# A change to a kernel

A Trainium2 kernel in raw Bass. Each change is traced through the code before it is run; then its result is given, and at the end why.

## The inputs

From the reference program:

~~~python
kernel_name = 'mk_audio_tower_d1_tok_audfeat256_r4_4c1b69'
~~~

The reference program's inputs, by name, type and shape:

~~~text
x: float32 [8, 4, 375]
L0_tok_W1: float32 [64, 4]
L0_tok_b1: float32 [64]
L0_tok_W2: float32 [64, 64]
L0_tok_b2: float32 [64]
L0_tok_W3: float32 [64, 4]
L0_tok_b3: float32 [64]
L0_tok_W4: float32 [64, 64]
L0_tok_b4: float32 [64]
L0_attn_edge_index: int32 [2, 16384]
L0_attn_edge_attr: float32 [16384, 3]
L0_attn_Wq: float32 [64, 64]
L0_attn_bq: float32 [64]
L0_attn_Wk: float32 [64, 64]
L0_attn_bk: float32 [64]
L0_attn_Wv: float32 [64, 64]
L0_attn_bv: float32 [64]
L0_attn_Wo: float32 [64, 64]
L0_attn_bo: float32 [64]
L0_attn_We: float32 [3, 8]
L0_attn_be: float32 [8]
L0_ffn_W_gat: float32 [64, 16]
L0_ffn_att_src: float32 [4, 4]
L0_ffn_att_dst: float32 [4, 4]
L0_ffn_b_gat: float32 [16]
L0_ffn_ln_gamma: float32 [16]
L0_ffn_ln_beta: float32 [16]
L0_ffn_W1: float32 [4, 64, 128]
L0_ffn_b1: float32 [4, 128]
L0_ffn_W2: float32 [4, 128, 64]
L0_ffn_b2: float32 [4, 64]
L0_ffn_edge_index: int32 [2, 262144]
~~~

## The kernel

This version passes the check below. Parts that the changes do not touch are left out, as marked.

~~~python
from contextlib import ExitStack
from itertools import chain
import numpy as np
import concourse.bass as bass
from concourse import mybir
F32 = mybir.dt.float32
F16 = mybir.dt.float16
BF16 = mybir.dt.bfloat16
I32 = mybir.dt.int32
ALU = mybir.AluOpType
ACT = mybir.ActivationFunctionType
AX = mybir.AxisListType.X
MAX_ALL = bass.bass_isa.ReduceOp.max
B, DIN, L, D = 8, 4, 375, 64
STEPS = 8
H, HD = 8, 8
M = B * L
P = 125
KT = L // P
NT = M // P
GH, EX = 4, 4
GF = GH * EX
HID = 2 * D
E_ATT = 16384
JA = E_ATT // 128
E_GAT = 262144
JG = E_GAT // 128
LAST = M - 1
EPS = 1e-5
NEG = -1e30
MAGIC = 12582912.0
CAP = 104
OWN_PARTS, OWN_KEEP = 8, 24
RANKS = 8
# ... lines 35 to 42 stand in the diff
GROUP = 64
PART, KEEP = 128, 24
REAL_PART, KEEP_REAL = 256, 24
N_REAL = JG // REAL_PART
REALS = N_REAL * KEEP_REAL
BELOW = M - 0.75
NOT_COUNTED = -65536.0
NPART = JG // PART
WIDE, MORE = 1024, 16
NWIDE = JG // WIDE
KEPT = NPART * KEEP + NWIDE * MORE
HOTS = KEPT // 16
LO, HI = 64, 47
HALF_IOTA = 192
FINDS = (L + 7) // 8
RES = 2 * GH + GF
Q_PART = (0, 0, 1, 0, 2, 1)
K_PART = (0, 1, 0, 2, 0, 1)
BIAS_ROW = 8 * len(Q_PART)
MAX_ROW = BIAS_ROW + 3
MAX_PARTS = 2
ONES_ROW = 3 * H
def constants():
    bf = mybir.dt.np(BF16)
    sel = np.zeros((128, 2, 3, 4, 128), np.float32)
    ext = np.zeros((128, 4, 128), np.float32)
    q_ones = np.zeros((128, 1), np.float32)
    for h in range(H):
        pair, base = h // 2, 64 * (h % 2)
        for c, (qp, kp) in enumerate(zip(Q_PART, K_PART)):
            for d in range(HD):
                sel[h * HD + d, 0, qp, pair, base + c * HD + d] = 1
                sel[64 + h * HD + d, 1, kp, pair, base + c * HD + d] = 1
        for part in range(3):
            q_ones[base + BIAS_ROW + part] = 1
            ext[64 + h * 3 + part, pair, base + BIAS_ROW + part] = 1
# ... lines 79 to 94 left out
def graph_transformer_block(nc, x, w_step, w_in, w_mix, w_c,
# ... lines 96 to 100 left out
    with ctx:
        def sb(name, shape, dt=F32):
            return ctx.enter_context(nc.sbuf_tensor(name, shape, dt))
        def sem(name):
            return ctx.enter_context(nc.semaphore(name))
# ... lines 106 to 260 left out
        over_i = sb("over_i", [1, 2], I32)
# ... lines 262 to 266 left out
        gate = sb("gate", [128, NT, EX])
# ... lines 268 to 274 left out
        yexp = view(0, 0, [NT, EX, D])
# ... lines 276 to 335 left out
        scoreT_full = sem("scoreT_full")
        max_done = sem("max_done")
        exp_done = sem("exp_done")
        negmax_ready = sem("negmax_ready")
        maxT_ready = sem("maxT_ready")
        max0_in = sem("max0_in")
        max1_in = sem("max1_in")
        gat_done = sem("gat_done")
        gat_read = sem("gat_read")
        tab_ready = sem("tab_ready")
        tab_out = sem("tab_out")
        lastrow_in = sem("lastrow_in")
        gathered = sem("gathered")
        gathered_mid = sem("gathered_mid")
        packed_in = sem("packed_in")
        extra_counted = sem("extra_counted")
        starts_done = sem("starts_done")
        lanes_ready = sem("lanes_ready")
        picks_done = sem("picks_done")
        pack_ready = sem("pack_ready")
        spread_ready = sem("spread_ready")
        spread_done = sem("spread_done")
        spread_read = sem("spread_read")
        ends_known = sem("ends_known")
        lists_ready = sem("lists_ready")
        hid_full = sem("hid_full")
        hid_ready = sem("hid_ready")
        y_full = sem("y_full")
        y_copied = sem("y_copied")
        exp_in = sem("exp_in")
        exp_out = sem("exp_out")
        res_ready = sem("res_ready")
        near_out = sem("near_out")
        middle_out = sem("middle_out")
        late_out = sem("late_out")
        ends_late = sem("ends_late")
# ... lines 372 to 378 stand in the diff
        flags_done = sem("flags_done")
        over_own = sem("over_own")
        over_ready = sem("over_ready")
        g_next = sem("g_next")
        g_raw_in = sem("g_raw_in")
        g_lists = sem("g_lists")
        g_gathered = sem("g_gathered")
        g_rows_in = sem("g_rows_in")
        g_ends_gathered = sem("g_ends_gathered")
        g_exp_in = sem("g_exp_in")
        g_exp_out = sem("g_exp_out")
        g_res = sem("g_res")
        g_res_out = sem("g_res_out")
        g_ends_in = sem("g_ends_in")
        ones_set = sem("ones_set")
        xT_ones_set = sem("xT_ones_set")
        cut = sem("cut")
        ncut = sem("ncut")
        rden_ready = sem("rden_ready")
        block = ctx.enter_context(nc.Block())
        class Own:
            def __init__(self, eng, own):
                self.eng, self.own, self.n = eng, own, 0
            def did(self, ins):
                ins.then_inc(self.own, 1)
                self.n += 1
            def settle(self):
                self.eng.wait_ge(self.own, self.n)
        def take(eng, s, n):
            eng.wait_ge(s, n)
            eng.sem_clear(s)
        def if_lists_overflowed(eng, body, at_end=None):
            eng.wait_ge(over_ready, 1)
            over = eng.value_load(over_i[0:1, 0:1], min_val=0, max_val=1)
            with eng.If(over > 0):
                with eng.Fori(0, E_GAT // GROUP) as i:
                    body(i)
                if at_end:
                    at_end()
        SOON = B - 2
# ... lines 419 to 426 stand in the diff
        N_UPPER, N_LOWER = NT - TOP, TOP
        N_CONSTS = 5
        TOK_ORDER = (0, 2, 4, 6, 1, 3, 5, 7)
        C_BANK, VAR_BANK = (0, 1, 3, 4), (5, 2, 5, 2)
        N_WEIGHTS = 11
        FIRST = [("qk", 0, 0), ("q0", 0, 0), ("k0", 0, 0), ("score", 0, 0), ("score", 1, 0), ("q1", 0, 0), ("k1", 0, 0),
                 ("score", 2, 0), ("q2", 0, 0), ("k2", 0, 0), ("score", 3, 0), ("q3", 0, 0), ("k3", 0, 0), ("score", 4, 0),
                 ("cut0", 0, 0), ("qk", 0, 1), ("v", 0, 0), ("rows0", 0, 0), ("rows1", 0, 0), ("score", 5, 0), ("max0", 0, 0), ("q0", 0, 1), ("k0", 0, 1),
                 ("score", 6, 0), ("q1", 0, 1), ("k1", 0, 1), ("score", 7, 0), ("q2", 0, 1), ("k2", 0, 1),
                 ("cut1", 0, 0), ("q3", 0, 1), ("k3", 0, 1), ("rows2", 0, 0), ("rows3", 0, 0)]
        ASIDE = [[("pv0", -1), ("qk", 2)], [("max1", 0), ("norm1", -1)], [("q0", 2), ("k0", 2)], [("cut0", 1), ("onT", -1), ("v", 1)],
                 [("pv1", 0), ("out", -1)], [("max0", 1), ("q1", 2), ("k1", 2)], [("norm0", 0), ("q2", 2), ("k2", 2)],
                 [("cut1", 1), ("q3", 2), ("k3", 2)]]
        row_at = []
        PRIVATE = ("score", "step", "cut0", "cut1", "extra")
        MADE_BY = {"norm0": "pv1", "norm1": "pv0", "onT": "norm1", "out": "onT"}
        def order(ahead, behind=1):
            seq = []
            for k in range(H):
                aside = [(kind, k, off) for kind, off in ASIDE[k]]
                extra = [("extra", k, 0)]
                seq.append(("step", k, 0))
                seq += extra + aside if k in (0, H // 2) else aside + extra
            if not ahead:
                seq += [("pv0", H, 0), ("norm1", H, 0), ("onT", H, 0), ("out", H, 0)]
            return [step for step in seq if -behind <= step[2] <= ahead]
        row_at += [[kind for kind, _, _ in FIRST if kind not in PRIVATE].index(f"rows{q}") for q in range(B // 2)]
        def shared(seq):
            return sum(kind not in PRIVATE for kind, _, _ in seq)
        N_FIRST, N_ZERO, N_TURN = shared(FIRST), shared(order(2, 0)), shared(order(2))
        N_SIX = N_FIRST + N_ZERO + (B - 3) * N_TURN
        N_SEVEN = N_SIX + shared(order(1))
        N_SHARED = N_SEVEN + shared(order(0))
        def freed(half, i):
            return (odd_free if i % 2 else even_free), half + i // 2 + 1
# ... lines 462 to 465 left out
        def bc(ap, axis, shape):
            return ap.unsqueeze(axis).to_broadcast(shape)
# ... lines 468 to 483 left out
        def _(sp):
# ... lines 485 to 517 left out
            part_out(0, NEAR, near_out)
            sp.wait_ge(res_ready, 2)
            part_out(NEAR, SPLIT, middle_out)
# ... lines 521 to 525 left out
            part_out(SPLIT, CAP, late_out)
# ... lines 527 to 534 left out
            for half, t in enumerate((UPPER, LOWER)):
                sp.wait_ge(out_ready, half + 1)
# ... lines 537 to 539 left out
        def _(pool):
# ... lines 541 to 547 left out
                        out=attr[0:P, k, :], out_offset=None, in_=att_attr,
                        in_offset=bass.IndirectOffsetOnAxis(ap=last_i[0:P, k:k + 1], axis=0)).then_inc(attr_in, 16)
            def constant_rows():
                pool.memset(xb[D:D + 1, :, :], 1.0).then_inc(ones_set, 1)
                pool.wait_ge(ones_set, 1)
                pool.memset(onT[D:D + 1, :], 1.0).then_inc(ones_set, 1)
                pool.wait_ge(ones_set, 2)
                pool.memset(vv[:, :, :, :], 0.0).then_inc(ones_set, 1)
            pool.wait_ge(xT_ones_set, 1)
            pool.wait_ge(edges_in, 32)
            pool.tensor_scalar(f_below, dst_i, -1.0, BELOW, ALU.mult, ALU.add).then_inc(counts_keyed, 1)
            pool.tensor_scalar(f_count, src_i, float(LAST), NOT_COUNTED, ALU.is_lt, ALU.mult).then_inc(counts_keyed, 1)
            pool.wait_ge(counts_keyed, 2)
            pool.tensor_tensor(f_count, f_count, f_below, ALU.add).then_inc(counts_keyed, 1)
            pool.wait_ge(counts_keyed, 3)
            gather_attributes()
            pool.wait_ge(keys_done, 1)
            constant_rows()
            pool.wait_ge(slots_ready, 1)
            pool.wait_ge(exchange_zeroed, 16)
            for c in range(CAP):
                pool.indirect_dma_start(
                    out=exchange, out_offset=bass.IndirectOffsetOnAxis(ap=slot_i[:, c:c + 1], axis=0),
                    in_=lane_list[:, c:c + 1], in_offset=None,
                    bounds_check=P * SLOTS - 1, oob_is_err=False).then_inc(scattered, 16)
            pool.wait_ge(scattered, 16 * CAP)
            pool.dma_start(own_tab[0:P, :], exchange.rearrange("(p s) a -> p (s a)", p=P)).then_inc(table_in, 16)
            def gather_rows(first, end, done):
                for c in range(first, end):
                    pool.indirect_dma_start(
                        out=got[:, c, :], out_offset=None, in_=node_rows,
                        in_offset=bass.IndirectOffsetOnAxis(ap=src_idx[:, c:c + 1], axis=0)).then_inc(done, 16)
            def gather_ends(first, end, done, table=edge_rows, idx=end_idx):
                for t in range(first, end):
                    pool.indirect_dma_start(
                        out=ends[:, t, :], out_offset=None, in_=table,
# ... lines 584 to 596 stand in the diff
            gather_ends(TOP, NT, ends_in, part_rows[0:P * NEAR, :], part_idx)
            pool.wait_ge(middle_out, 16)
            gather_ends(MID, TOP, ends_late, part_rows[0:P * SPLIT, :], part_idx)
            pool.wait_ge(late_out, 16)
            gather_ends(0, MID, ends_late, part_rows, part_idx)
            def landed(done, n, tell):
                pool.wait_ge(done, 16 * n)
                pool.dma_reset(range(done.num, done.num + 1))
                pool.sem_clear(done)
                pool.sem_inc(tell, 1)
            def group_rows(i):
                take(pool, g_lists, 1)
                gather_rows(0, GROUP, g_gathered)
                landed(g_gathered, GROUP, g_rows_in)
                take(pool, g_res_out, 16)
# ... lines 612 to 628 stand in the diff
                rows = slice(32 * (b // 2), 32 * (b // 2) + n)
                return rows, tok_x[rows, b, :]
            def add_input(b, stop):
                rows, x_rows = ones_and_x(b, 6)
                return pe.matmul(ps[:, b, 0:L], win[rows, :], x_rows, start=True, stop=stop)
            def turned(b, r):
                return b % 4 > 1 and r % 2 == 1
            def quarter(b, r, way):
                at = 64 * (way ^ turned(b, r - 1))
                to = 64 * (way ^ turned(b, r))
                return pe.matmul(ps[to:to + 64, b, 0:L], wstep[at:at + 64, at:at + 64],
                                 state[at:at + 64, b, 2 * way:2 * way + L], start=False, stop=True)
            pe.wait_ge(tok_in, 80)
            for b in TOK_ORDER:
                add_input(b, True).then_inc(tok_sum, 1)
            pe.wait_ge(state_zeroed, 1)
            pe.wait_ge(step_in, 16)
            for r in range(1, STEPS):
                for four in (0, 4):
                    for j in range(four, four + 4):
                        pe.wait_ge(tok_state, (r - 1) * B + (j + 1))
                        add_input(TOK_ORDER[j], False)
                    for j in (four, four + 2):
                        one, two = TOK_ORDER[j:j + 2]
                        for way in range(2):
                            for b in (one, two):
                                mm = quarter(b, r, way)
                                if way:
                                    mm.then_inc(tok_sum, 1)
            pe.wait_ge(mix_in, 80)
            pe.wait_ge(tok_state, STEPS * B)
            pe.wait_ge(vals_ready, 1)
            for k in range(KT):
                mm = pe.transpose(ps[0:P, 7, k * 128:(k + 1) * 128], last_val[:, k * P:(k + 1) * P], eye[:, :])
            mm.then_inc(last_turned, 1)
            def mixed(b):
# ... lines 665 to 705 left out
            def pass_through(kind, par, half, i, b, made):
# ... lines 707 to 714 left out
                elif kind == "v":
# ... lines 716 to 718 left out
                elif kind in ("q0", "q1", "q2", "q3"):
# ... lines 720 to 731 left out
                elif kind in ("max0", "max1"):
# ... lines 733 to 738 left out
                elif kind in ("pv0", "pv1"):
# ... lines 740 to 745 left out
                elif kind in ("norm0", "norm1"):
# ... lines 747 to 749 left out
                elif kind in ("rows0", "rows1", "rows2", "rows3"):
                    for k in range(KT):
                        mm = pe.transpose(misc[0:P, k * 128:(k + 1) * 128], hT[:, int(kind[4]), k * P:(k + 1) * P], eye[:, :])
                elif kind == "onT":
# ... lines 754 to 756 left out
                elif kind == "out":
# ... lines 758 to 772 left out
            for kind, k, off in FIRST[1:]:
# ... lines 774 to 786 left out
                elif kind not in PRIVATE:
# ... lines 788 to 790 left out
            def turn(b, par, half, i, ahead, behind=1):
                made = {}
                for kind, k, off in order(ahead, behind):
# ... lines 794 to 811 left out
                    elif kind not in PRIVATE:
# ... lines 813 to 879 left out
            for n in range(ROUNDS):
                if n == SPREAD + 1:
# ... lines 882 to 885 left out
                if n == SPREAD + 1:
# ... lines 887 to 899 left out
        def _(act):
# ... lines 901 to 935 left out
            def passed(kind, par, half, i, b):
# ... lines 937 to 943 left out
                elif kind == "v":
# ... lines 945 to 948 left out
                elif kind in ("q0", "q1", "q2", "q3"):
# ... lines 950 to 952 left out
                elif kind in ("k0", "k1", "k2", "k3"):
                    act.wait_ge(misc_full, 2 * half + (i + 1))
                    act.activation(kst[:, par, int(kind[1]), :], ps[:, bank, 0:L], ACT.Copy).then_inc(free, 1)
                elif kind in ("max0", "max1"):
# ... lines 957 to 961 left out
                elif kind in ("pv0", "pv1"):
                    act.wait_ge(misc_full, 2 * half + (i + 1))
                    act.activation(oT[:, 1 if kind == "pv0" else 0, :], ps[:, bank, 0:L], ACT.Copy).then_inc(free, 1)
                elif kind in ("rows0", "rows1", "rows2", "rows3"):
# ... lines 966 to 971 left out
                elif kind == "onT":
# ... lines 973 to 995 left out
            def turn(b, par, half, i, ahead, behind=1):
                for kind, k, off in order(ahead, behind):
# ... lines 998 to 1012 left out
                    elif kind not in PRIVATE:
# ... lines 1014 to 1023 left out
            for q in range(1, B // 2):
                columns_in(q)
            def exponentials(n, out_, in_):
                act.wait_ge(exp_in, n)
                act.activation(out_, in_, ACT.Exp).then_inc(exp_out, 1)
            for n in range(ROUNDS):
                _, e, _ = round_of(n)
                act.wait_ge(hid_full, n + 1)
                act.wait_ge(y_full, n + 1)
                act.activation(hid[:, n % SLOTS_OF_HID, :], ps[:, n % SLOTS_OF_HID, 0:L], ACT.Gelu,
                               bias=b1s[:, e:e + 1]).then_inc(hid_ready, 1)
                for k, (at, c0, c1) in enumerate(((NEAR_EXP, 0, NEAR), (MID_EXP, NEAR, SPLIT), (LATE_EXP, SPLIT, CAP))):
                    if n == at:
                        exponentials(k + 1, expo[0:P, :, c0:c1, :], expo[0:P, :, c0:c1, :])
            def group_exponentials(i):
                take(act, g_exp_in, 1)
                act.activation(expo[0:P, :, :, :], expo[0:P, :, :, :], ACT.Exp).then_inc(g_exp_out, 1)
                take(act, g_exp_in, 1)
                act.activation(wts[0:P, 0:2, :, :], wts[0:P, 0:2, :, :], ACT.Exp).then_inc(g_exp_out, 1)
            def other_weights():
                act.activation(wts[0:P, 1:3, :, :], wts[0:P, 1:3, :, :], ACT.Exp).then_inc(g_exp_out, 1)
            def other_weights_again():
                take(act, g_exp_in, 1)
                other_weights()
            exponentials(4, wts[0:P, 1:3, :, :], wts[0:P, 1:3, :, :])
            if_lists_overflowed(act, group_exponentials, other_weights_again)
            def deviation(k, t):
                act.wait_ge(var_ready, 3 + k)
                act.activation(stat[0:P, 3, t], stat[0:P, 0, t], ACT.Sqrt, scale=1.0 / GF, bias=eps[0:P, 0:1]).then_inc(std_ready, 1)
            def weigh(t, first, end):
                n = t.stop - t.start
                for i in range(first, end):
                    e, j = i // n, t.start + i % n
                    act.activation(yexp[0:P, j, e, :], yexp[0:P, j, e, :], ACT.Copy, scale=gate[0:P, j, e:e + 1]).then_inc(act_weighed, 1)
            exponentials(5, wts[0:P, 0:2, UPPER, :], wts[0:P, 0:2, UPPER, :])
# ... lines 1059 to 1070 stand in the diff
        def _(v):
            own = Own(v, vec)
            did, settle = own.did, own.settle
            did(v.memset(state[:, :, 0:1], 0.0))
            v.memset(state[:, :, L + 1:L + 2], 0.0).then_inc(state_zeroed, 1)
            did(v.memset(eps[:, :], EPS))
            did(v.memset(flags[:, :], 0.0))
            did(v.memset(ones_of[:, :], 1.0))
            did(v.memset(biasT[:, :], 1.0))
            did(v.memset(adst_e[:, :, :], 0.0))
            for idx in (src_idx, end_idx, part_idx):
                did(v.memset(idx[:, :], 0))
            v.wait_ge(tgt_in, 80)
            for k in range(2):
                did(v.tensor_copy(search[:, k, 0:JA], tgt_i[:, :]))
            did(v.tensor_scalar(own_row[:, :], part[:, :], float(JA) / RANKS, float(JA), ALU.mult, ALU.add))
            did(v.tensor_scalar(lane_no[:, :], part[:, :], 1.0 / RANKS, None, ALU.mult))
            for k in range(PACKS):
                did(v.tensor_scalar(place_no[:, k:k + 1], part[:, :], 1.0 / RANKS, 128.0 * k - NOWHERE, ALU.mult, ALU.add))
            settle()
            for g in range(FINDS):
                k, n = divmod(8 * g, HALF_IOTA)
                did(v.max_index(found[:, 8 * g:8 * g + 8], iota[:, 8 * g:8 * g + 8], search[:, k, 0:JA + n + 8]))
            settle()
            did(v.tensor_scalar(edge_no[:, :], found[:, :], -1.0, own_row[:, 0:1], ALU.mult, ALU.add))
            settle()
            v.scalar_tensor_tensor(out=last_val[:, :], in0=found[:, :], scalar=float(JA), in1=edge_no[:, :],
                                   op0=ALU.is_lt, op1=ALU.mult).then_inc(vals_ready, 1)
            v.wait_ge(edges_in, 32)
            def edge_keys(src, dst, key, own_tile, tile, tmp):
                did(v.tensor_scalar(tmp, dst, 1.0 / P, 0.504 - 1.0, ALU.mult, ALU.add))
                settle()
                did(v.tensor_scalar(tile, tmp, MAGIC, -MAGIC, ALU.add, ALU.add))
                settle()
                did(v.tensor_scalar(tmp, tile, float(2 ** TILE_BITS * P - 1), -1.0, ALU.mult, ALU.add))
                settle()
# ... lines 1107 to 1359 left out
            def nearer_ends():
                at = s1[0:P, :, 0]
                did(v.tensor_scalar(over_cols[0:P, 3:4], part[0:P, :], float(NEAR) / RANKS, None, ALU.mult))
                did(v.tensor_scalar(over_cols[0:P, 4:5], part[0:P, :], float(SPLIT - 2 * NEAR) / RANKS, float((P - 1) * NEAR), ALU.mult, ALU.add))
                did(v.tensor_scalar(over_cols[0:P, 5:6], part[0:P, :], float(EXTRA + NEAR - SPLIT) / RANKS, float((P - 1) * (SPLIT - NEAR)),
                                    ALU.mult, ALU.add))
                did(v.tensor_scalar(at[:, TOP:NT], endf[0:P, 1, TOP:NT], float(NEAR - 1), None, ALU.min))
                did(v.tensor_scalar(at[:, MID:TOP], endf[0:P, 1, MID:TOP], float(SPLIT - 1), None, ALU.min))
                did(v.tensor_copy(at[:, 0:MID], endf[0:P, 1, 0:MID]))
                did(v.tensor_scalar(over_cols[0:P, 0:1], endf[0:P, 0, 0:1], -float(SPLIT), 0.0, ALU.add, ALU.max))
                did(v.tensor_copy(picks[0:P, 0:EXTRA], src_idx[0:P, SPLIT:CAP]))
# ... lines 1371 to 1374 left out
                did(v.tensor_scalar(in_middle, at, float(NEAR), over_cols[0:P, 4:5], ALU.is_ge, ALU.mult))
                did(v.tensor_scalar(in_last, at, float(SPLIT), over_cols[0:P, 5:6], ALU.is_ge, ALU.mult))
# ... lines 1377 to 1380 left out
                did(v.tensor_scalar(flags[0:P, 0:1], endf[0:P, 0, TOP:TOP + 1], float(NEAR), None, ALU.is_gt))
                did(v.tensor_scalar(flags[0:P, 1:2], endf[0:P, 0, MID:MID + 1], float(SPLIT), None, ALU.is_gt))
# ... lines 1383 to 1416 left out
            def spread_rows():
                v.wait_ge(packed_in, 16 * PACKS)
                wide4 = [128, PACKS, EXTRA, GF + GH]
                v.tensor_tensor(spread[:, :, :, :], bc(packed[:, :, :], 2, wide4), bc(col_hot[:, :, :], 3, wide4),
                                ALU.mult).then_inc(spread_ready, 1)
            def spread_in():
                v.wait_ge(spread_done, 1)
                half = EXTRA // 2
                for j in range(2):
                    did(v.tensor_copy(got[0:P, SPLIT + j * half:SPLIT + (j + 1) * half, :],
                                      ps[0:P, 4 + j, 192:192 + half * (GF + GH)].rearrange("p (c f) -> p c f", f=GF + GH)))
                settle()
                v.sem_inc(spread_read, 1)
# ... lines 1430 to 1444 left out
            def passed(kind, par, half, i, b):
# ... lines 1446 to 1448 left out
                elif kind in ("norm0", "norm1"):
# ... lines 1450 to 1457 left out
                elif kind == "out":
# ... lines 1459 to 1469 left out
            for kind, k, off in FIRST:
# ... lines 1471 to 1473 left out
                elif kind in ("cut0", "cut1"):
# ... lines 1475 to 1499 left out
            def turn(b, par, half, i, ahead, behind=1):
                for kind, k, off in order(ahead, behind):
                    if kind == "step" and ahead:
                        maxima((b + 1) * H + k, k + 1 - 2 * (k % 2), 0)
                    elif kind in ("cut0", "cut1"):
                        cut_maxima(int(kind[3]), b + off)
                    elif kind == "extra":
# ... lines 1507 to 1510 left out
                    elif kind not in PRIVATE:
# ... lines 1512 to 1560 left out
            def expert_output(n):
                q, e, w = round_of(n)
                v.wait_ge(y_full, n + SLOTS_OF_HID + 1)
                v.tensor_tensor(yexp[0:P, 2 * KT * q:2 * KT * (q + 1), e, :].rearrange("p (j w) d -> p w j d", w=2)[:, w],
# ... lines 1565 to 1625 left out
                decay, weight = expo[0:P, 0, c, :], expo[0:P, 1, c, :]
                did(v.tensor_tensor(by_head(msg[0:P, c, :]), by_head(got[0:P, c, 0:GF]), bc(weight, 3, [P, n, GH, EX]), ALU.mult))
                for g in range(GH):
                    did(v.tensor_tensor_scan(res[0:P, c, GH + g], decay[:, :, g], weight[:, :, g],
                                             so_far(res[0:P, :, GH + g], 0.0), ALU.mult, ALU.add))
                settle()
                yield
                for f in range(GF):
                    if f == GF // 2:
                        yield
                    did(v.tensor_tensor_scan(res[0:P, c, 2 * GH + f], decay[:, :, f // EX], msg[0:P, c, f],
                                             so_far(res[0:P, :, 2 * GH + f], 0.0), ALU.mult, ALU.add))
                settle()
            def ask_exp(n):
                v.sem_inc(exp_in, 1)
                v.wait_ge(exp_out, n)
            def part_sums(k, done, n, c0, c1):
                v.wait_ge(done, n)
                for step, _ in enumerate(edge_sums(c0, c1, lambda: v.wait_ge(exp_out, k))):
                    if step == 0:
                        settle()
                        v.sem_inc(exp_in, 1)
                    yield
                v.sem_inc(res_ready, 1)
            near = part_sums(1, gathered, 16 * NEAR, 0, NEAR)
            middle = part_sums(2, gathered_mid, 16 * (SPLIT - NEAR), NEAR, SPLIT)
            late = part_sums(3, spread_read, 1, SPLIT, CAP)
            targets = NT // 2
            segment_ends()
            nearer_ends()
            hot_group(0)
            lanes_of_places()
            sources_of_places()
            v.wait_ge(flags_done, 1)
            v.tensor_reduce(flag_row[0:1, 0:1], ps[0:1, 5, 0:128], AX, ALU.max).then_inc(over_own, 1)
            v.wait_ge(over_own, 1)
# ... lines 1662 to 1685 stand in the diff
                    v.tensor_copy(clampT[0:2 * HI, :], ps[0:2 * HI, 7, 0:2 * LO]).then_inc(counts_sunk, 1)
                elif n == FOLD + 1:
                    v.wait_ge(counts_folded, 1)
                    v.tensor_copy(counts[:, :], ps[0:HI, 7, 256:256 + LO]).then_inc(counts_ready, 1)
            for work in (middle, late):
                for _ in work:
                    pass
            v.wait_ge(counts_turned, 1)
            did(v.tensor_copy(clamped[0:P, :], ps[0:P, 7, 320:320 + NT]))
            settle()
            clamped_scores()
            other_sums(lambda: ask_exp(4))
            did(v.tensor_reduce(beta[0:P, :], vecs[0:P, 4, :].rearrange("p (h e) -> p e h", h=GH), AX, ALU.add))
            did(v.tensor_copy(wins[0:P, :, :], bc(iota[0:P, 0:EX], 1, [P, NT, EX])))
            settle()
            did(v.tensor_scalar(beta[0:P, :], beta[0:P, :], 1.0 / GH, None, ALU.mult))
            v.wait_ge(ends_in, 16 * (NT - TOP))
            settle()
            def ask_group_exp():
                settle()
                v.sem_inc(g_exp_in, 1)
                take(v, g_exp_out, 1)
            r4 = [P, NT, GH]
            def group_sums(i):
                v.sem_clear(vec)
                own.n = 0
                v.sem_inc(g_next, 1)
                take(v, g_raw_in, 32)
                raw = [lane_tmp[0:P, k, 0:GROUP] for k in range(4)]
                key, tmp = own_tab[0:P, 0:GROUP], own_tab[0:P, GROUP:2 * GROUP]
                edge_keys(raw_i[0:P, 0, :], raw_i[0:P, 1, :], key, raw[0], raw[1], tmp)
                settle()
                did(v.scalar_tensor_tensor(out=tmp, in0=raw_i[0:P, 0, :], scalar=float(LAST), in1=key,
                                           op0=ALU.is_ge, op1=ALU.mult))
                settle()
                did(v.tensor_tensor(key, key, tmp, ALU.subtract))
# ... lines 1722 to 1743 left out
                for c in range(0, GROUP, 8):
                    did(v.max(own_list[0:P, c:c + 8], key))
                    settle()
                    did(v.match_replace(key, own_list[0:P, c:c + 8], key, -1.0))
                    settle()
                decode()
                membership()
                segment_ends()
                settle()
                v.sem_inc(g_lists, 1)
                target_scores(0, NT)
                take(v, g_rows_in, 1)
                for _ in edge_sums(0, CAP, ask_group_exp):
                    pass
                v.sem_inc(g_res, 1)
                take(v, g_ends_in, 1)
                g_real, g_max = gsq[0:P, :, 0:GH], gsq[0:P, :, GH:2 * GH]
                did(v.tensor_scalar(endf[0:P, 1, :], has_real[0:P, :], -1.0, -NEG, ALU.add, ALU.mult))
                settle()
                did(v.tensor_tensor(g_real, ends[0:P, :, 0:GH], bc(endf[0:P, 1, :], 2, r4), ALU.add))
                settle()
                did(v.tensor_tensor(g_max, g_real, acc[0:P, :, 0:GH], ALU.max))
                settle()
                did(v.tensor_tensor(wts[0:P, 0, :, :], acc[0:P, :, 0:GH], g_max, ALU.subtract))
                did(v.tensor_tensor(wts[0:P, 1, :, :], g_real, g_max, ALU.subtract))
                settle()
                did(v.tensor_copy(acc[0:P, :, 0:GH], g_max))
                ask_group_exp()
                did(v.tensor_tensor(wts[0:P, 1, :, :], wts[0:P, 1, :, :], bc(has_real[0:P, :], 2, r4), ALU.mult))
                settle()
                for part_, k in ((acc, 0), (ends, 1)):
                    did(v.tensor_tensor(part_[0:P, :, GH:2 * GH], part_[0:P, :, GH:2 * GH], wts[0:P, k, :, :], ALU.mult))
                    did(v.tensor_tensor(by_head(part_[0:P, :, 2 * GH:RES]), by_head(part_[0:P, :, 2 * GH:RES]),
                                        bc(wts[0:P, k, :, :], 3, [P, NT, GH, EX]), ALU.mult))
                settle()
# ... lines 1779 to 1786 stand in the diff
                did(v.memset(clamped[0:P, :], 0.0))
                settle()
                did(v.memset(acc[0:P, :, 0:GH], NEG))
                settle()
                with v.Fori(0, E_GAT // GROUP) as i:
                    group_sums(i)
                v.sem_clear(vec)
                own.n = 0
                did(v.tensor_copy(ends[0:P, :, :], acc[0:P, :, :]))
                did(v.memset(has_real[0:P, :], 1.0))
                settle()
                clamped_scores()
                other_sums(ask_group_exp)
                v.sem_inc(vec, counted - own.n)
            own.n = counted
            def finish(k, t):
                n = t.stop - t.start
                some4, some16, some44 = [P, n, GH], [P, n, GF], [P, n, GH, EX]
                real, top, other = e_real[:, t, :], e_clamp[:, t, :], mask[:, t, :]
                did(v.tensor_tensor(real, ends[0:P, t, 0:GH], bc(endf[0:P, 1, t], 2, some4), ALU.add))
                settle()
                did(v.tensor_tensor(top, other, real, ALU.max))
                settle()
                for m, e_ in enumerate((real, other)):
                    did(v.tensor_tensor(wts[0:P, m, t, :], e_, top, ALU.subtract))
                settle()
                v.sem_inc(exp_in, 1)
                v.wait_ge(exp_out, 5 + 2 * k)
                did(v.tensor_tensor(real, ends[0:P, t, GH:2 * GH], wts[0:P, 0, t, :], ALU.mult))
                did(v.tensor_tensor(other_den[0:P, t, :], other_den[0:P, t, :], wts[0:P, 1, t, :], ALU.mult))
                did(v.tensor_tensor(by_head(gnum[0:P, t, :]), by_head(ends[0:P, t, 2 * GH:RES]), bc(wts[0:P, 0, t, :], 3, some44), ALU.mult))
                settle()
                did(v.scalar_tensor_tensor(out=real, in0=real, scalar=1e-16, in1=other_den[0:P, t, :], op0=ALU.add, op1=ALU.add))
                did(v.tensor_tensor(by_head(gprod[0:P, t, :]), by_head(other_num[0:P, t, :]), bc(wts[0:P, 1, t, :], 3, some44), ALU.mult))
                settle()
# ... lines 1822 to 1834 left out
                settle()
                v.tensor_reduce(stat[0:P, 0, t], gsq[0:P, t, :], AX, ALU.add).then_inc(var_ready, 1)
                did(v.tensor_tensor(gprod[0:P, t, :], gnum[0:P, t, :], bc(vecs[0:P, 3, :], 1, some16), ALU.mult))
                settle()
                did(v.tensor_reduce(s1[0:P, t, :], gprod[0:P, t, :].rearrange("p t (h e) -> p t e h", h=GH), AX, ALU.add))
                v.wait_ge(std_ready, 3 + k)
                did(v.reciprocal(stat[0:P, 1, t], stat[0:P, 3, t]))
                settle()
                sc = s2[0:P, t, :]
                did(v.tensor_tensor(s1[0:P, t, :], s1[0:P, t, :], bc(stat[0:P, 1, t], 2, some4), ALU.mult))
                settle()
                did(v.scalar_tensor_tensor(out=sc, in0=s1[0:P, t, :], scalar=1.0 / GH, in1=bc(beta[0:P, :], 1, some4),
                                           op0=ALU.mult, op1=ALU.add))
                settle()
                did(v.tensor_reduce(stat[0:P, 0, t], sc, AX, ALU.max))
                settle()
                v.tensor_tensor(gate[0:P, t, :], sc, bc(stat[0:P, 0, t], 2, some4), ALU.subtract).then_inc(exp_in, 1)
                for d in range(1, EX):
                    did(v.tensor_tensor(pairs_won[0:P, d - 1, t, 0:EX - d], sc[:, :, 0:EX - d], sc[:, :, d:EX], ALU.is_ge))
                for d in range(1, EX):
                    won = pairs_won[0:P, d - 1, t, 0:EX - d]
                    settle()
                    did(v.tensor_tensor(wins[0:P, t, 0:EX - d], wins[0:P, t, 0:EX - d], won, ALU.add))
                    settle()
                    did(v.tensor_tensor(wins[0:P, t, d:EX], wins[0:P, t, d:EX], won, ALU.subtract))
                settle()
                did(v.tensor_scalar(s3[0:P, t, :], wins[0:P, t, :], 2.0, None, ALU.is_ge))
                settle()
                v.wait_ge(exp_out, 6 + 2 * k)
                did(v.tensor_tensor(gate[0:P, t, :], gate[0:P, t, :], s3[0:P, t, :], ALU.mult))
                settle()
                did(v.tensor_reduce(stat[0:P, 0, t], gate[0:P, t, :], AX, ALU.add))
                settle()
                did(v.reciprocal(stat[0:P, 1, t], stat[0:P, 0, t]))
                settle()
                v.tensor_tensor(gate[0:P, t, :], gate[0:P, t, :], bc(stat[0:P, 1, t], 2, some4), ALU.mult).then_inc(gates_ready, 1)
# ... lines 1871 to 1897 stand in the diff
            L0_attn_edge_index, L0_attn_edge_attr, L0_attn_Wq, L0_attn_bq, L0_attn_Wk, L0_attn_bk, L0_attn_Wv,
            L0_attn_bv, L0_attn_Wo, L0_attn_bo, L0_attn_We, L0_attn_be, L0_ffn_W_gat, L0_ffn_att_src,
            L0_ffn_att_dst, L0_ffn_b_gat, L0_ffn_ln_gamma, L0_ffn_ln_beta, L0_ffn_W1, L0_ffn_b1, L0_ffn_W2,
            L0_ffn_b2, L0_ffn_edge_index):
    cat = np.concatenate
    z = np.zeros((D, D), np.float32)
    step = cat([cat([L0_tok_W2.T, z], 1), cat([z, L0_tok_W2.T], 1)], 0)
    one_half = cat([L0_tok_W1.T, L0_tok_b1[None], L0_tok_b2[None]], 0)
    wv = np.zeros((D + 1, H, HD + 1), np.float32)
    wv[:D, :, :HD] = L0_attn_Wv.reshape(D, H, HD)
    wv[D, :, :HD] = L0_attn_bv.reshape(H, HD)
    wv[D, :, HD] = 1
    w_in, w_c = np.zeros((128, 2 * D), np.float32), np.zeros((128, D), np.float32)
    for q in range(B // 2):
        w_in[32 * q:32 * q + 6] = cat([one_half, one_half], 1)
        w_c[32 * q:32 * q + 7] = cat([L0_tok_W3.T, L0_tok_b3[None], L0_tok_b4[None], L0_tok_b4[None]], 0)
    w1 = cat([L0_ffn_W1, L0_ffn_W1], 1)
    return {
        "x": cat([x, np.ones((B, 3, L), np.float32)], 1),
        "w_step": step,
        "w_in": w_in,
        "w_mix": cat([L0_tok_W4.T, L0_tok_W4.T], 0),
        "w_c": w_c,
        "att_tgt": L0_attn_edge_index[1].reshape(128, JA)[:, ::-1],
        "att_attr": L0_attn_edge_attr,
        "w_qk": cat([cat([L0_attn_Wq, L0_attn_bq[None]], 0), cat([L0_attn_Wk, L0_attn_bk[None]], 0)], 1),
        "w_v": wv.reshape(D + 1, (HD + 1) * H),
        "w_o": cat([L0_attn_Wo, L0_attn_bo[None]], 0),
        "w_e": cat([L0_attn_We, L0_attn_be[None]], 0),
        "w_gat": cat([cat([L0_ffn_W_gat, z[:, :GF]], 1), cat([z[:, :GF], L0_ffn_W_gat], 1)], 0),
        "att_vec": np.stack([L0_ffn_att_src.reshape(-1), L0_ffn_att_dst.reshape(-1), L0_ffn_b_gat,
                             L0_ffn_ln_gamma, L0_ffn_ln_beta]),
        "w1": np.transpose(w1, (1, 0, 2)),
        "b1": L0_ffn_b1.T,
        "b2": L0_ffn_b2[None],
        "w2": np.transpose(L0_ffn_W2, (1, 0, 2)),
# ... lines 1934 to 1951 left out
~~~

## The check

Each version is built for the chip and then run in the instruction-level simulator with its race detector on. The run must end, and the outputs must be finite and agree with the reference within bounds. A version can fail by a data race, a semaphore race, a deadlock, NaN or inf, wrong values, a read of memory that it has not written, or a refusal by the build. The simulator fills memory that was never written with NaN and refuses most reads of bytes that still belong to an earlier tile.

## Change 1, to the kernel above

~~~diff
--- before.py
+++ after.py
@@ -35,8 +35,8 @@
 SLOTS = 128 * RANKS
 SRC_BITS, TILE_BITS = 12, 5
 SKIP = float(P * SLOTS + 72000)
-NEAR, SPLIT = 60, 76
-TOP, MID = 11, 7
+NEAR, SPLIT = 56, 76
+TOP, MID = 12, 7
 EXTRA = CAP - SPLIT
 PACKS = 2
 NOWHERE = 1000.0
@@ -372,7 +372,6 @@
         ends_in = sem("ends_in")
         gates_ready = sem("gates_ready")
         act_weighed = sem("act_weighed")
-        pool_weighed = sem("pool_weighed")
         out_ready = sem("out_ready")
         out_done = sem("out_done")
         flags_ready = sem("flags_ready")
@@ -419,8 +418,8 @@
         ROUNDS_AHEAD = 3
         PIECES = {2: (2, 0, 0, 1, 2, 0, 1, 0), 1: (1, 0, 1, 1, 3, 1, 1, 0), 0: (3, 3, 3, 3, 3, 3, 3, 3)}
         ROUNDS = B * EX
-        SPREAD = 21
-        NEAR_EXP, MID_EXP, LATE_EXP = SPREAD + 4, SPREAD + 8, SPREAD + 10
+        NEAR_AT, SPREAD, MID_AT, LATE_AT = 17, 20, 24, 28
+        NEAR_EXP, MID_EXP, LATE_EXP = NEAR_AT + 4, MID_AT + 4, 30
         FOLD = 27
         SLOTS_OF_HID = 4
         UPPER, LOWER = slice(TOP, NT), slice(0, TOP)
@@ -584,13 +583,12 @@
                         in_offset=bass.IndirectOffsetOnAxis(ap=idx[:, t:t + 1], axis=0)).then_inc(done, 16)
             pool.wait_ge(lists_ready, 1)
             pool.wait_ge(tab_out, 16)
-            gather_rows(0, NEAR - 4, gathered)
+            gather_rows(0, NEAR, gathered)
             pool.wait_ge(pack_ready, 1)
             for k in range(PACKS):
                 pool.indirect_dma_start(
                     out=packed[:, k, :], out_offset=None, in_=node_rows,
                     in_offset=bass.IndirectOffsetOnAxis(ap=pack_idx[:, k:k + 1], axis=0)).then_inc(packed_in, 16)
-            gather_rows(NEAR - 4, NEAR, gathered)
             gather_rows(NEAR, SPLIT, gathered_mid)
             pool.wait_ge(ends_known, 1)
             pool.wait_ge(near_out, 16)
@@ -612,17 +610,6 @@
                 gather_ends(0, NT, g_ends_gathered)
                 landed(g_ends_gathered, NT, g_ends_in)
             if_lists_overflowed(pool, group_rows)
-            def weigh(e, t):
-                pool.tensor_tensor(yexp[0:P, t, e, :], yexp[0:P, t, e, :], bc(gate[0:P, t, e], 2, [P, t.stop - t.start, D]),
-                                   ALU.mult).then_inc(pool_weighed, 1)
-            pool.wait_ge(gates_ready, 1)
-            weigh(3, UPPER)
-            weigh(2, UPPER)
-            pool.wait_ge(pool_weighed, 2)
-            pool.tensor_tensor(yexp[0:P, UPPER, 3, :], yexp[0:P, UPPER, 3, :], yexp[0:P, UPPER, 2, :], ALU.add).then_inc(pool_weighed, 1)
-            pool.wait_ge(gates_ready, 2)
-            weigh(3, LOWER)
-            weigh(2, LOWER)
         @block.tensor
         def _(pe):
             def ones_and_x(b, n):
@@ -1059,12 +1046,12 @@
             deviation(0, UPPER)
             exponentials(6, gate[0:P, UPPER, :], gate[0:P, UPPER, :])
             act.wait_ge(gates_ready, 1)
-            weigh(UPPER, 0, 3)
+            weigh(UPPER, 0, 9)
             exponentials(7, wts[0:P, 0:2, LOWER, :], wts[0:P, 0:2, LOWER, :])
-            weigh(UPPER, 3, 16)
+            weigh(UPPER, 9, 24)
             deviation(1, LOWER)
             exponentials(8, gate[0:P, LOWER, :], gate[0:P, LOWER, :])
-            weigh(UPPER, 16, 2 * N_UPPER)
+            weigh(UPPER, 24, 3 * N_UPPER)
             act.wait_ge(gates_ready, 2)
             weigh(LOWER, 0, 2 * N_LOWER)
         @block.vector
@@ -1662,24 +1649,27 @@
             v.tensor_scalar(over_i[0:1, 0:1], flag_row[0:1, 0:1], 0.0, None, ALU.is_gt).then_inc(over_ready, 1)
             v.wait_ge(over_ready, 1)
             v.sem_inc(y_copied, 2)
+            over = v.value_load(over_i[0:1, 0:1], min_val=0, max_val=1)
             for n in range(ROUNDS):
                 expert_output(n)
                 if n + 1 < HOTS:
                     hot_group(n + 1)
                 if n < targets:
                     target_scores(2 * n, 2 * n + 2)
-                if n == SPREAD:
-                    spread_rows()
+                if n == NEAR_AT:
                     next(near)
-                    spread_in()
-                elif n == SPREAD + 1:
+                elif n == NEAR_AT + 1:
                     for _ in near:
                         pass
-                elif n == SPREAD + 4:
+                elif n == SPREAD:
+                    spread_rows()
+                elif n == SPREAD + 1:
+                    spread_in()
+                elif n == MID_AT:
                     next(middle)
-                elif SPREAD + 5 <= n < SPREAD + 8:
+                elif MID_AT < n < LATE_AT:
                     next(middle, None)
-                elif n >= SPREAD + 8:
+                elif n >= LATE_AT:
                     next(late, None)
                 if n == HOTS:
                     v.wait_ge(hist_done, HOTS)
@@ -1779,8 +1769,6 @@
                 did(v.tensor_tensor(acc[0:P, :, GH:RES], acc[0:P, :, GH:RES], ends[0:P, :, GH:RES], ALU.add))
                 settle()
             counted = own.n
-            v.wait_ge(over_ready, 1)
-            over = v.value_load(over_i[0:1, 0:1], min_val=0, max_val=1)
             with v.If(over > 0):
                 v.wait_ge(ends_late, 16 * TOP)
                 did(v.memset(acc[0:P, :, :], 0.0))
@@ -1871,27 +1859,30 @@
             def add(e, t):
                 return v.tensor_tensor(h[0:P, t, :], h[0:P, t, :], yexp[0:P, t, e, :], ALU.add)
             finish(0, UPPER)
+            v.wait_ge(gates_ready, 1)
+            for j in range(TOP, NT):
+                did(v.scalar_tensor_tensor(out=h[0:P, j, :], in0=yexp[0:P, j, 3, :], scalar=gate[0:P, j, 3:4],
+                                           in1=h[0:P, j, :], op0=ALU.mult, op1=ALU.add))
             v.wait_ge(ends_late, 16 * TOP)
             finish(1, LOWER)
-            v.wait_ge(act_weighed, N_UPPER)
-            did(add(0, UPPER))
             settle()
-            v.wait_ge(act_weighed, 2 * N_UPPER)
-            did(add(1, UPPER))
+            for e in range(2):
+                v.wait_ge(act_weighed, (e + 1) * N_UPPER)
+                did(add(e, UPPER))
+                settle()
+            v.wait_ge(act_weighed, 3 * N_UPPER)
+            add(2, UPPER).then_inc(out_ready, 1)
+            v.wait_ge(gates_ready, 2)
+            for e in (2, 3):
+                did(v.tensor_tensor(yexp[0:P, LOWER, e, :], yexp[0:P, LOWER, e, :], bc(gate[0:P, LOWER, e], 2, [P, N_LOWER, D]), ALU.mult))
+            for e in (2, 3, 0):
+                settle()
+                if e == 0:
+                    v.wait_ge(act_weighed, 3 * N_UPPER + N_LOWER)
+                did(add(e, LOWER))
             settle()
-            v.wait_ge(pool_weighed, 3)
-            add(3, UPPER).then_inc(out_ready, 1)
-            v.wait_ge(act_weighed, 2 * N_UPPER + N_LOWER)
-            did(add(0, LOWER))
-            settle()
-            v.wait_ge(pool_weighed, 4)
-            did(add(3, LOWER))
-            settle()
-            v.wait_ge(act_weighed, 2 * N_UPPER + 2 * N_LOWER)
-            did(add(1, LOWER))
-            settle()
-            v.wait_ge(pool_weighed, 5)
-            add(2, LOWER).then_inc(out_ready, 1)
+            v.wait_ge(act_weighed, 3 * N_UPPER + 2 * N_LOWER)
+            add(1, LOWER).then_inc(out_ready, 1)
 _ARGS = ("x", "w_step", "w_in", "w_mix", "w_c", "att_tgt", "att_attr", "w_qk", "w_v", "w_o", "w_e",
          "w_gat", "att_vec", "w1", "b1", "b2", "w2", "gat_src", "gat_dst")
 def layouts(x, L0_tok_W1, L0_tok_b1, L0_tok_W2, L0_tok_b2, L0_tok_W3, L0_tok_b3, L0_tok_W4, L0_tok_b4,
~~~

### Trace

1. The diff, hunk by hunk.
 - Constants: NEAR 60→56, TOP 11→12. NT = 3000/125 = 24, so N_UPPER = N_LOWER = 12.
 - `pool_weighed` is removed.
 - Schedule: NEAR_AT 17, SPREAD 21→20, MID_AT 24, LATE_AT 28; NEAR_EXP 21, MID_EXP 28, LATE_EXP 30.
 - GpSimd: all 56 near gathers precede the pack gathers; the `weigh` block on `yexp` goes.
 - ScalarE: `weigh(UPPER)` runs 0..36 in three pieces, LOWER 0..24.
 - VectorE rounds: near, spread, middle and late move; `spread_in` moves one round after `spread_rows`; `value_load` moves up.
 - VectorE tail: experts 3 (UPPER) and 2, 3 (LOWER) are weighed on VectorE; the waits change.

2. Gather counts. `gather_rows(0, NEAR, gathered)` issues 56 DMAs, 896 increments; `part_sums(1, gathered, 16 * NEAR, ...)` waits for 896. Middle: 20 gathers, 320, awaited as `16 * (SPLIT - NEAR)` = 320. Ends: UPPER has 12 on `ends_in`, awaited as 16*(24-12) = 192. LOWER has 5 + 7 = 12 on `ends_late`, awaited as 16*12. All agree. The clip `float(NEAR - 1)` and the flag `float(NEAR)` follow the name, so more lists whose UPPER edges run beyond 56 merely take the overflow path.

3. Can the packs starve behind the larger near batch? GpSimd waits on `pack_ready` after 56 gathers. Its producer is not fully printed, but `lanes_of_places()` and `sources_of_places()` are called before the round loop, and no printed wait there depends on a later round. Near needs only `gathered`.

4. ScalarE's exponentials against VectorE's rounds. At round 17 VectorE adds to `exp_in`; at round 18 it drains near, which waits for `exp_out` 1. ScalarE provides that after its round 21, which needs `hid_full` 22 and `y_full` 22. `expert_output(17)` waits for 17 + 5 = 22, so `y_full` is there. The hidden product for 21 is three rounds ahead of 18, as before (old pair 22 and 25). Middle: asked at 24, used from 25, given at 28. Late: asked at 28, used at 29, given at 30, one round earlier than before on both sides (29 and 31). Same distances; no cycle here.

5. ScalarE `act_weighed`: 9 + 15 + 12 = 36 UPPER, then 24 LOWER, 60 in all. Waits: 12, 24, 36, 48, 60. Expert e of UPPER is complete at 12(e+1), and LOWER expert 0 at 48. Each wait names the data added. ScalarE's `exponentials(7, ...)` is asked by `finish(1, LOWER)`, which no longer waits on any weighing, so that chain closes.

6. New VectorE fused adds: `in0=yexp[0:P, j, 3, :], scalar=gate[0:P, j, 3:4], in1=h[0:P, j, :]`. All operands are in SBUF, start at partition 0, and the scalar is `[P, 1]` fp32. The same-engine read of `gate` needs a semaphore, since the Trainium skill's VectorE page says the drain does not make a read after write safe. `v.wait_ge(gates_ready, 1)` supplies it. `yexp` was written many instructions earlier, before that increment. Each j touches its own rows of `h`.

7. Tail chain on `h`: `settle()` precedes add 0, follows adds 0 and 1, and add 2 bumps `out_ready`. LOWER: both products use `did`, the loop settles before adds 2, 3 and 0, and a last `settle()` precedes add 1. Removing the GpSimd block removes its readers and writers along with its waits. `out_ready` reaches 1 for UPPER and 2 for LOWER. The tail holds.

8. `value_load` moved up: `v.wait_ge(over_ready, 1)` stands just above it and `over_i` is not rewritten in the printed lines. Fine.

9. The spread handshake. Old, VectorE at n = 21: `expert_output(21)`, `spread_rows()`, near, `spread_in()`, and only then `expert_output(22)`. TensorE acts at its n = 22 in two places under `if n == SPREAD + 1:`. New: `spread_rows()` after `expert_output(20)`, then `expert_output(21)`, then `spread_in()`. TensorE acts at n = 21. So relative to TensorE's round, `spread_in` now comes after one more `expert_output`.

10. Does that matter? `spread_in` reads `ps[0:P, 4 + j, 192:...]`, banks 4 and 5, from column 192. One expert output is KT*D = 3*64 = 192 columns, and `v.sem_inc(y_copied, 2)` follows the flag read in bank 5. This points to outputs alternating over banks 4 and 5, columns 0 to 191, with two buffers. The Trainium skill's PSUM page makes two engines on one bank and quadrant an error even at disjoint columns. In the old kernel output 22 was already allowed by `y_copied` once output 21 was copied, which came before `spread_in()`, so only a TensorE wait on `spread_read` before output 22 could keep it from hitting `spread_in`.

11. That wait would belong to the second `if n == SPREAD + 1:`. The name and the explicit `v.sem_inc(spread_read, 1)` after `settle()` fit a reader on another engine. Its body is left out, so this is inferred from the passing schedule.

12. Run the new one with it. VectorE n = 20: `spread_ready` is raised. TensorE n = 21: spread products, `spread_done`, then it waits for `spread_read` before output 21. VectorE n = 21: `expert_output(21)` first executes `v.wait_ge(y_full, n + SLOTS_OF_HID + 1)`, which is 26, the count output 21 makes. `spread_in()` stands behind it. TensorE waits for VectorE and VectorE for TensorE: a cycle on every schedule. Were there no such wait, output 22 could enter bank 4 or 5 while `spread_in` reads both.

13. Weighing. Counts, tail and exponentials close. The spread handshake is the one place where the order between two engines changed while TensorE's side stayed. The likeliest result is a hang in round 21; a bank conflict is the lesser alternative, and a pass needs a TensorE order in the left-out lines that already lets output 21 go first.

Verdict before the run: it deadlocks (chance of passing: 38 in 100).

### Result

The version deadlocked.

~~~text
DeadlockException: Deadlock detected!
simulate(): machine quiescent with 11 timeline(s) still parked — deadlock:
  Core 0: PE waits for DVE, DVE waits for PE.
  The program has branches, so an instruction said to be still to come may never run.
  Core 0: PE is stuck at I-3249 (EventSemaphore, just before kernel.py:860): spread_read (Sem180) is 0 and must be >= 1. DVE I-5941 (EventSemaphore, just before kernel.py:1551) would add 1, but comes 5 instructions after I-5933, where DVE is stuck.
  Core 0: DVE is stuck at I-5933 (TensorTensor, kernel.py:1551): y_full (Sem185) is 25 and must be >= 26. PE I-3252 (Matmult, kernel.py:860) would add 1, but comes 3 instructions after I-3249, where PE is stuck; 10 more instructions would add to it.
  Core 0: ACT is stuck at I-4364 (Activation, kernel.py:1020): y_full (Sem185) is 25 and must be >= 26. PE I-3252 (Matmult, kernel.py:860) would add 1, but comes 3 instructions after I-3249, where PE is stuck; 10 more instructions would add to it.
  Core 0: SP is stuck at I-121 (DMACopy, kernel.py:515)
~~~

## Trying a fix

Step 12 found it. PE's `spread_read` wait precedes I-3252, which would bring `y_full` to 26; DVE's I-5933, in `expert_output(21)`, needs that count and precedes I-5941, which would raise `spread_read`. ACT's 26 is a consequence. The repair must put `spread_in()` before `expert_output(21)`.

~~~diff
--- before.py
+++ after.py
@@ -1664,5 +1664,4 @@
                 elif n == SPREAD:
                     spread_rows()
-                elif n == SPREAD + 1:
                     spread_in()
                 elif n == MID_AT:
~~~

`spread_in()` now follows `spread_rows()` in round 20, so `spread_read` rises before VectorE asks for output 21, the order the passing kernel had one round later. Near stays at 17 and 18, and the near, middle and late exponentials keep their distances. The left-out TensorE lines likely raise `spread_done` without needing output 21 copied. The remaining risk is a fault that the hang hid in rounds 22 to 31 or in the rewritten tail. Chance of passing: 84 in 100.

The patched version passed the check.

The pass confirms that raising `spread_read` before `expert_output(21)` breaks the cycle, and the rewritten tail ran in it too; the patched version was not run on a chip. The patch cures the fault but gives up the round between `spread_rows()` and `spread_in()`. Calling `spread_rows()` straight after `expert_output(20)` would leave `hot_group(21)` between them, untested. The forecast on `spread_done` guessed at left-out lines. The word "must" in the repair is too strict: it holds only while TensorE waits on `spread_read` before output 21, and moving that wait behind output 21 would also open this cycle, untested.

## Why change 1 failed

A reply that the other engine needs before its next output must be given before that output is awaited; the order comes from the code and the message. Before the change, `spread_rows()`, `next(near)` and `spread_in()` all stood in round 21, ahead of `expert_output(22)`. A chip would hang too: the Trainium skill's hang page lists an unsatisfiable set of semaphore waits as a usual cause.

The trace in hindsight. The forecast was right, and step 12 decided it. Steps 10 to 12 rested on left-out lines: TensorE's wait on `spread_read` before its output was inferred from the explicit `v.sem_inc(spread_read, 1)` and from how the old schedule was kept safe. The result settles that doubt, since PE is stuck on exactly that semaphore. The lesser alternative in steps 12 and 13, an output entering bank 4 or 5 during `spread_in`, is ruled out at round 21 by that wait. The failing version hung before the tail of steps 5 to 7; the patch leaves the tail alone and the patched version passed with it. One wording in step 5 is false, without effect on the forecast: `finish(1, LOWER)` "no longer" waits on any weighing, but the old code too called it before its first `act_weighed` wait.

To carry over. When a handshake between two engines is moved inside a round loop, list for each engine what it does between the request and the reply; a wait for the other engine's next output, placed before the reply, closes a cycle if that engine waits for the reply before making the output.
